# A change to a kernel

A Trainium2 kernel in raw Bass. Each change is traced through the code before it is run; then its result is given, and at the end why.

## The inputs

The reference program's inputs, by name, type and shape:

~~~text
x: float32 [2, 192, 64, 64]
L0_conv_w_qkv: float32 [576, 192]
L0_conv_b_qkv: float32 [576]
L0_conv_w_dw: float32 [576, 1, 3, 3]
L0_conv_b_dw: float32 [576]
L0_conv_w_proj: float32 [192, 192]
L0_conv_b_proj: float32 [192]
L0_conv_temperature: float32 [4, 1, 1]
L1_conv_ln_w: float32 [192]
L1_conv_ln_b: float32 [192]
L1_conv_Wq: float32 [192, 192]
L1_conv_Wk: float32 [192, 192]
L1_conv_Wv: float32 [192, 192]
L1_conv_w1: float32 [1]
L1_conv_w2: float32 [1]
~~~

## The kernel

This version passes the check below. Parts that the changes do not touch are left out, as marked.

~~~python
from contextlib import ExitStack
import concourse.bass as bass
from concourse import mybir
F32 = mybir.dt.float32
F16 = mybir.dt.float16
F32R = mybir.dt.float32r
ALU = mybir.AluOpType
ACT = mybir.ActivationFunctionType
AX_X = mybir.AxisListType.X
B, C, HH, WW = 2, 192, 64, 64
N = HH * WW
HEADS, HD = 4, 48
CT, CP = 2, 96
P = 128
HALF = 64
KR = HALF + HD
CH = 512
NCH = N // CH
KT = N // P
NB = 1024
NBL = N // NB
# ... lines 22 to 28 stand in the diff
MOVES = 16 * (4 + 4 + 2 + 4)
TILES_PAIR = 3
# ... lines 31 to 39 stand in the diff
    with ExitStack() as ctx:
        def sb(name, shape, dt=F32):
            return ctx.enter_context(nc.sbuf_tensor(name, shape, dt))
        def sem(name):
            return ctx.enter_context(nc.semaphore(name))
        NT = B * CT
        xin = sb("gn_x", [CP, NT, N])
        group = sb("gn_group", [CP, CP])
        stats = sb("gn_stats", [CP, NT, NCH, 6])
        mv = sb("gn_mv", [CP, NT, 2])
        mean = sb("gn_mean", [CP, NT])
        dev = sb("gn_dev", [CP, NT])
        var = sb("gn_var", [CP, NT])
        half = sb("gn_half", [CP, NT])
        y = sb("gn_y", [CP, NT])
# ... lines 55 to 65 left out
        with nc.Block() as block:
# ... lines 67 to 77 left out
            def _(pool):
# ... lines 79 to 81 left out
                pool.tensor_tensor(y[:, :], var[:, :], half[:, :], ALU.pow).then_inc(powed, 1)
# ... lines 83 to 89 left out
            def _(dve):
# ... lines 91 to 106 left out
                link(dve.tensor_tensor(dev[:, :], dev[:, :], dev[:, :], ALU.mult))
# ... lines 108 to 113 left out
                link(dve.scalar_tensor_tensor(out=t[:, :], in0=var[:, :], scalar=-0.5, in1=y[:, :], op0=ALU.mult, op1=ALU.mult))
                link(dve.tensor_tensor(t[:, :], t[:, :], y[:, :], ALU.mult))
                link(dve.scalar_tensor_tensor(out=y[:, :], in0=t[:, :], scalar=1.5, in1=y[:, :], op0=ALU.add, op1=ALU.mult))
                for i in range(NT):
                    dve.tensor_scalar(xin[:, i, :], xin[:, i, :], mean[:, i:i + 1], y[:, i:i + 1],
                                      ALU.subtract, ALU.mult).then_inc(z_made, 1)
class Uses:
    def __init__(self, base):
        self.base, self.n = base, 0
    def next(self):
        self.n += 1
        return self.base + self.n - 1, (self.n - 1) % 2
def layer0(nc, z_dram, w_qkv, vecs, temperature, consts, ss_dram, rn_dram, o_dram):
    with ExitStack() as ctx:
        def sb(name, shape, dt=F32):
            return ctx.enter_context(nc.sbuf_tensor(name, shape, dt))
        def psum(name, shape):
            return ctx.enter_context(nc.psum_tensor(name, shape, F32))
        def sem(name):
            return ctx.enter_context(nc.semaphore(name))
        ZS = 4
        z = sb("z", [CP, ZS, CT, CH])
        w = sb("w", [CP, TILES_PAIR, CT, P])
        vec = sb("vec", [P, TILES_PAIR, TAPS + 2])
        pad = sb("pad", [KR, PW, PW])
# ... lines 139 to 144 stand in the diff
        mhalf = sb("mhalf", [P, 2, KT])
        u = sb("u", [KR, NB])
        hi = sb("hi", [KR, 2, NB], F16)
        lo = sb("lo", [KR, 2, NB], F16)
        q_a = sb("q_a", [P, 2, N], F16)
        k_a = sb("k_a", [P, 2, N], F16)
        q_b = sb("q_b", [P, 2, N // 2], F16)
        k_b = sb("k_b", [P, 2, N], F16)
        vt = sb("vt", [P, 2, KT, HALF])
        prob = sb("prob", [P, PR, NB])
        acc_s = sb("acc_s", [P, CH])
        rden = sb("rden", [P, CH])
        o_s = sb("o_s", [P, 2, CH])
        ident = sb("ident", [P, P])
        ones_blk = sb("ones_blk", [P, P])
# ... lines 160 to 166 stand in the diff
        z_in = [sem(f"z_in{i}") for i in range(ZS)]
        w_in = [sem(f"w_in{i}") for i in range(TILES_PAIR)]
        const_in = sem("const_in")
        help_full = sem("help_full")
        help_free = sem("help_free")
        conv_op = sem("conv_op")
        sq_done = sem("sq_done")
        ss_out = sem("ss_out")
        ss_in = sem("ss_in")
        norm_asked = sem("norm_asked")
        powed = sem("powed")
        norm_op = sem("norm_op")
        rn_out = sem("rn_out")
        rn_in = sem("rn_in")
        unit_op = sem("unit_op")
        lo_done = sem("lo_done")
        split_in = [sem(f"split_in{i}") for i in range(2)]
        cur_set = sem("cur_set")
        scores = sem("scores")
        exped = sem("exped")
        pv_done = sem("pv_done")
        acc_free = sem("acc_free")
        o_op = sem("o_op")
        o_out = sem("o_out")
        o_stored = sem("o_stored")
# ... lines 192 to 197 stand in the diff
            @block.sync
            def _(sp):
                sp.dma_start(ident[:, :], consts["ident"]).then_inc(const_in, 16)
                sp.dma_start(ones_blk[:, :], consts["ones_blk"]).then_inc(const_in, 16)
                sp.dma_start(den_sel[:, :], consts["den_sel"]).then_inc(const_in, 16)
                sp.dma_start(temp[:, :], temperature.partition_broadcast(P)).then_inc(const_in, 16)
                def load_w(slot, tile):
                    sp.dma_start(w[:, slot, :, :].rearrange("p c (h o) -> p c h o", h=2)[:, :, :, 0:HD],
                                 w_qkv[tile]).then_inc(w_in[slot], 16)
                    for h in range(2):
                        sp.dma_start(vec[h * HALF:h * HALF + HD, slot, :], vecs[tile, h]).then_inc(w_in[slot], 16)
                def load_z(chunks, tile, batch, taken):
                    for c in chunks:
                        if taken is not None:
                            sp.wait_ge(help_full, taken + c % ZS)
                        sp.dma_start(z[:, c % ZS, :, :],
                                     z_dram[batch, :, c * CH:(c + 1) * CH].rearrange("(t p) n -> p t n", p=CP)
                                     ).then_inc(z_in[c % ZS], 16)
                def store_block(g, j):
                    sp.wait_ge(o_op, NBL * g + j + 2)
                    for h in range(2):
                        sp.dma_start(o_dram[g, :, j * NB + h * CH:j * NB + (h + 1) * CH],
                                     o_s[h * HALF:h * HALF + HD, j % 2, :]).then_inc(o_out, 16)
                    sp.wait_ge(o_out, 32 * (NBL * g + j + 1))
# ... lines 222 to 233 stand in the diff
                        sp.dma_start(sq[h * HALF:h * HALF + HD, :],
                                     rn_dram[h:h + 1, :].partition_broadcast(HD)).then_inc(rn_in, 16)
                def split_out(slot, k, scores_needed):
                    if scores_needed is not None:
                        sp.wait_ge(scores, scores_needed)
                    for c in range(4):
                        cols = slice(c * NB, (c + 1) * NB)
                        half = slice(c * CH, (c + 1) * CH)
                        sp.wait_ge(unit_op, 8 * k + 2 * c + 2)
                        for dst, src in ((q_a[0:HD], hi[0:HD]), (q_a[HD:2 * HD], hi[0:HD]), (k_a[0:HD], hi[HALF:KR]),
                                         (k_a[2 * HD:P], hi[HALF:HALF + REST])):
                            sp.dma_start(dst[:, slot, cols], src[:, c % 2, :]).then_inc(split_in[c % 2], 16)
                        for r in range(4):
                            sp.dma_start(k_b[r * REST:r * REST + TAIL, slot, cols], hi[HALF + REST:KR, c % 2, :]).then_inc(split_in[c % 2], 16)
                        sp.wait_ge(lo_done, 4 * k + c + 1)
                        for dst, src in ((k_a[HD:2 * HD], lo[HALF:KR]), (q_a[2 * HD:P], lo[0:REST])):
                            sp.dma_start(dst[:, slot, cols], src[:, c % 2, :]).then_inc(split_in[c % 2], 16)
                        for r in range(4):
                            sp.dma_start(q_b[r * REST:r * REST + TAIL, slot, half], lo[REST:HD, c % 2, (r % 2) * CH:(r % 2 + 1) * CH]
                                         ).then_inc(split_in[c % 2], 16)
                sp.sem_inc(o_stored, 2)
                sp.wait_ge(zero_set, 1)
                for t in range(TILES_PAIR):
                    load_w(t, t)
# ... lines 258 to 265 stand in the diff
                    base, g = USE_FIRST + i * USE_PAIR, 2 * i
                    if not last:
                        sp.wait_ge(conv_op, CONV_OPS * (3 * i + 2))
                        for t in range(2):
                            load_w(t, 3 * i + 3 + t)
# ... lines 271 to 277 stand in the diff
                    store_block(g, 2)
                    store_block(g, 3)
                    base, g = base + USE_EVEN, g + 1
                    if not last:
                        sp.wait_ge(conv_op, CONV_OPS * (3 * i + 3))
                        load_w(2, 3 * i + 5)
                        nxt = (i + 1) // 2
                        load_z(range(4), 3 * i + 3, nxt, base)
                        load_z(range(4, 8), 3 * i + 3, nxt, base + 1)
# ... lines 287 to 294 stand in the diff
                        split_out(0, g + 1, 2 * STEPS * g + 1)
                    store_block(g, 2)
                    store_block(g, 3)
                with sp.Fori(0, PAIRS - 1) as i:
                    pair(i, False)
                pair(PAIRS - 1, True)
            @block.gpsimd
            def _(pool):
# ... lines 303 to 308 stand in the diff
                pool.memset(vt[:, :, :, HD:HD + 1], 1.0).then_inc(vt_set, 1)
                def prepare(k, convs):
                    pool.wait_ge(conv_op, CONV_OPS * convs)
                    for c in range(4):
                        cols = slice(c * NB, (c + 1) * NB)
                        pool.tensor_tensor(sq[:, cols], qk[:, cols], qk[:, cols], ALU.mult).then_inc(sq_done, 1)
                    pool.wait_ge(norm_asked, k + 1)
                    pool.tensor_tensor(nry[:, :, :], nrm[:, :, :], mhalf[:, :, :], ALU.pow).then_inc(powed, 1)
                    for c in range(4):
# ... lines 318 to 323 stand in the diff
                    if not last:
                        prepare(2 * i + 2, 3 * i + 4)
                with pool.Fori(0, PAIRS - 1) as i:
                    pair(i, False)
                pair(PAIRS - 1, True)
            @block.scalar
            def _(act):
                def head(slot, g):
                    act.wait_ge(cur_set, g + 1)
                    for a in range(STEPS):
                        act.wait_ge(scores, 2 * (STEPS * g + a) + 2)
# ... lines 335 to 341 stand in the diff
                    head(1, 2 * i + 1)
                    head(0, 2 * i + 2)
                head(1, 2 * PAIRS - 1)
            @block.tensor
            def _(pe):
                def project(slot, tile, c, use):
                    n, bank = use
                    helper_free(n)
                    pe.wait_ge(z_in[c % ZS], 16 * (2 * tile + c // ZS + 1))
                    for t in range(CT):
                        ins = pe.matmul(ps_h[0:KR, bank, :], w[:, slot, t, 0:KR], z[:, c % ZS, t, :],
                                        start=(t == 0), stop=(t == CT - 1))
                    ins.then_inc(help_full, 1)
# ... lines 355 to 366 stand in the diff
                    for m4 in range(4):
                        m = q * 4 + m4
                        ins = pe.transpose(ps_h[:, bank, m4 * P:m4 * P + KR], vv[:, m * P:(m + 1) * P], ident[0:KR, 0:KR])
                    ins.then_inc(help_full, 1)
                def denominators(g, j, use):
                    n, bank = use
                    helper_free(n)
                    pe.wait_ge(acc_free, NBL * g + j + 3)
                    pe.matmul(ps_h[:, bank, :], den_sel[:, :], acc_s[:, :], start=True, stop=True).then_inc(help_full, 1)
                uses = Uses(0)
                pe.wait_ge(const_in, 16 * NCONST)
# ... lines 378 to 385 stand in the diff
                pe.wait_ge(conv_op, CONV_OPS * 2)
                for q in range(8):
                    transpose_v(q, uses.next())
                def score(slot, g, a):
                    if a == 0:
                        for c in range(2):
                            pe.wait_ge(split_in[c], MOVES * 2 * (g + 1))
                    for n in (a, a + 1):
                        j, m = n // KT, n % KT
                        pe.wait_ge(exped, STEPS * g + n + 1)
                        for h in range(2):
                            cols = slice(j * NB + h * CH, j * NB + (h + 1) * CH)
                            pe.matmul(ps_s[:, n % 2, h * CH:(h + 1) * CH], k_a[:, slot, m * P:(m + 1) * P],
                                      q_a[:, slot, cols], start=True, stop=False)
                    for n in (a, a + 1):
                        j, m = n // KT, n % KT
                        for h in range(2):
                            r = REST * (2 * (n % 2) + h)
                            pe.matmul(ps_s[:, n % 2, h * CH:(h + 1) * CH], k_b[r:r + TAIL, slot, m * P:(m + 1) * P],
                                      q_b[r:r + TAIL, slot, j * CH:(j + 1) * CH], start=False, stop=True).then_inc(scores, 1)
                def head(slot, g, base, prep, last=False):
                    uses = Uses(base)
                    def weigh(a):
                        j, m = a // KT, a % KT
                        pe.wait_ge(exped, STEPS * g + a + 3)
                        if m == 0:
                            pe.wait_ge(acc_free, NBL * g + j + 1)
                        for h in range(2):
                            ins = pe.matmul(ps_a[h * HALF:(h + 1) * HALF, j % 2, :], vt[:, slot, m, :],
                                            prob[:, a % PR, h * CH:(h + 1) * CH], start=(m == 0), stop=(m == KT - 1))
                        ins.then_inc(pv_done, 1)
                    for a in range(0, STEPS, 2):
                        if a + 2 < STEPS:
                            score(slot, g, a + 2)
                        elif not last:
                            score(1 - slot, g + 1, 0)
                        if a == 0:
                            pe.wait_ge(help_free, base - 1)
                        weigh(a)
                        weigh(a + 1)
                        for n in (a, a + 1):
                            j, m = n // KT, n % KT
                            prep(j, m, uses)
                            if j >= 1 and m == DEN_AT[j]:
                                denominators(g, j - 1, uses.next())
                    denominators(g, NBL - 1, uses.next())
                def even(i):
                    def prep(j, m, uses):
                        if j == 0 and m in range(3, 19, 2):
# ... lines 435 to 442 stand in the diff
                def odd(i, last):
                    def prep(j, m, uses):
                        if last:
                            return
                        if j == 0 and m in range(3, 19, 2):
# ... lines 448 to 455 stand in the diff
                            project(1, 3 * i + 4, m - 22, uses.next())
                        if j == 3 and m in range(16, 32, 2):
                            if m == 16:
                                pe.wait_ge(conv_op, CONV_OPS * (3 * i + 5))
                            transpose_v((m - 16) // 2, uses.next())
                    head(1, 2 * i + 1, USE_FIRST + i * USE_PAIR + USE_EVEN, prep, last)
                pe.wait_ge(help_free, USE_FIRST)
                score(0, 0, 0)
                with pe.Fori(0, PAIRS - 1) as i:
                    even(i)
                    odd(i, False)
                even(PAIRS - 1)
                odd(PAIRS - 1, True)
            @block.vector
            def _(dve):
                def full(n):
                    dve.wait_ge(help_full, n + 1)
                def evac_project(slot, c, use):
                    n, bank = use
                    full(n)
                    rows = slice(1 + c * ROWS, 1 + (c + 1) * ROWS)
                    dve.tensor_scalar(pad[:, rows, 1:WW + 1], ps_h[0:KR, bank, :].rearrange("p (r c) -> p r c", c=WW),
                                      vec[0:KR, slot, 0:1], None, ALU.add).then_inc(help_free, 1)
                def conv(slot, dst, tiles, n_free):
                    dve.wait_ge(help_free, n_free)
                    for tap in range(TAPS):
                        dy, dx = tap // 3, tap % 3
                        for h in range(2):
                            r0 = h * (HH // 2)
                            src = pad[:, r0 + dy:r0 + dy + HH // 2, dx:dx + WW]
                            out = dst[:, h * N // 2:(h + 1) * N // 2].rearrange("p (r c) -> p r c", c=WW)
                            if tap == 0:
                                ins = dve.tensor_scalar(out, src, vec[0:KR, slot, 1:2], vec[0:KR, slot, 10:11],
                                                        ALU.mult, ALU.add)
                            else:
                                dve.wait_ge(conv_op, CONV_OPS * tiles + 2 * tap + h - 1)
# ... lines 492 to 501 stand in the diff
                        dve.wait_ge(rn_out, 16 * k)
# ... lines 503 to 517 stand in the diff
                        cols = slice(c * NB, (c + 1) * NB)
                        if c >= 1:
                            dve.wait_ge(lo_done, 4 * k + c)
                        elif not (isinstance(k, int) and k == 0):
                            dve.wait_ge(lo_done, 4 * k)
                        for h in range(2):
                            r = slice(h * HALF, h * HALF + HD)
                            ins = dve.tensor_tensor(u[r, :], qk[r, cols], sq[r, cols], ALU.mult)
                        ins.then_inc(unit_op, 1)
                        dve.wait_ge(unit_op, 8 * k + 2 * c + 1)
                        if c >= 2 or not (isinstance(k, int) and k == 0):
                            dve.wait_ge(split_in[c % 2], MOVES * (2 * k + c // 2))
                        dve.tensor_copy(hi[:, c % 2, :], u[:, :]).then_inc(unit_op, 1)
                def evac_vt(slot, q, use):
                    n, bank = use
                    full(n)
                    dve.tensor_copy(vt[:, slot, q * 4:(q + 1) * 4, 0:HD],
                                    ps_h[:, bank, :].rearrange("p (m d) -> p m d", d=P)[:, :, slot * HALF:slot * HALF + HD]
                                    ).then_inc(help_free, 1)
                def set_cur(slot, g):
# ... lines 538 to 545 stand in the diff
                    dve.tensor_copy(acc_s[:, :], ps_a[:, j % 2, :]).then_inc(acc_free, 1)
                def finish(g, j, use):
                    n, bank = use
                    full(n)
                    dve.reciprocal(rden[:, :], ps_h[:, bank, :]).then_inc(help_free, 1)
                    dve.wait_ge(help_free, n + 1)
                    dve.wait_ge(o_stored, NBL * g + j + 1)
                    dve.tensor_tensor(o_s[:, j % 2, :], acc_s[:, :], rden[:, :], ALU.mult).then_inc(o_op, 1)
                dve.sem_inc(acc_free, 2)
                dve.sem_inc(o_op, 1)
                dve.wait_ge(const_in, 16 * NCONST)
                dve.tensor_scalar(tabs[:, :], temp[:, :], -1.0, None, ALU.mult).then_inc(vstep, 1)
# ... lines 558 to 583 stand in the diff
                    evac_vt(0, q, uses.next())
                def even(i):
                    uses = Uses(USE_FIRST + i * USE_PAIR)
                    g = 2 * i
                    set_cur(1, g + 1)
                    dve.wait_ge(w_in[2], 48 * (i + 1))
                    for c in range(8):
                        evac_project(2, c, uses.next())
# ... lines 592 to 599 stand in the diff
                    split(g + 1)
                    copy_acc(g, 2)
                    finish(g, 2, uses.next())
                    dve.wait_ge(pv_done, STEPS * g + 1)
                    for q in range(8):
                        evac_vt(1, q, uses.next())
                    copy_acc(g, 3)
                    finish(g, 3, uses.next())
                def odd(i, last):
                    uses = Uses(USE_FIRST + i * USE_PAIR + USE_EVEN)
                    g = 2 * i + 1
                    if not last:
                        set_cur(0, g + 1)
                        dve.wait_ge(w_in[0], 48 * (i + 2))
                        for c in range(8):
                            evac_project(0, c, uses.next())
                        conv(0, qk, 3 * i + 3, uses.base + uses.n)
# ... lines 617 to 624 stand in the diff
                        v_uses = uses.base + uses.n
                    copy_acc(g, 1)
                    finish(g, 1, uses.next())
                    if not last:
                        norms(g + 1)
                        conv(1, vv, 3 * i + 4, v_uses)
                        split(g + 1)
                    copy_acc(g, 2)
                    finish(g, 2, uses.next())
                    if not last:
                        dve.wait_ge(pv_done, STEPS * g + 1)
                        for q in range(8):
                            evac_vt(0, q, uses.next())
                    copy_acc(g, 3)
                    finish(g, 3, uses.next())
# ... lines 640 to 644 left out
def layer1(nc, x, o_dram, weights, consts, m_dram, r_dram, res_dram, q_dram, out):
    with ExitStack() as ctx:
        def sb(name, shape, dt=F32, scope=None):
            return (scope or ctx).enter_context(nc.sbuf_tensor(name, shape, dt))
        def psum(name, shape):
            return ctx.enter_context(nc.psum_tensor(name, shape, F32))
        def sem(name):
            return ctx.enter_context(nc.semaphore(name))
        QB = 1024
        NQ = N // QB
# ... lines 655 to 662 left out
        gp = sb("gp", [P, CT, N])
        g = gp[0:CP, :, :]
        prob = [gp[:, s, :] for s in range(2)]
        vb = sb("vb", [P, N])
        rn = sb("rn", [P, N])
# ... lines 668 to 689 left out
        sums = sb("sums", [P, 2, NQ])
# ... lines 691 to 693 left out
        with ExitStack() as first:
            xg = sb("xg", [CP, CT, N], F32, first)
# ... lines 696 to 698 left out
        kst = sb("kst", [P, RT, N], F32R)
# ... lines 700 to 742 left out
        exped = sem("exped1")
# ... lines 744 to 760 left out
        with nc.Block() as block:
            @block.sync
            def _(sp):
# ... lines 764 to 771 left out
                def image(b):
# ... lines 773 to 820 left out
                    def load_q(row, s):
                        sp.wait_ge(s_full, b * USE + PRO + NQ * (row - 1))
                        sp.dma_start(qs[:, s, :, :].bitcast(F32), q_dram[:, bass.ds(row * P, P)].rearrange("(t p) n -> p t n", p=P)
                                     ).then_inc(qs_in[s], 16)
                    def load_res(row, s):
                        sp.wait_ge(ot_stored, RB * b + row + 1)
                        sp.dma_start(res[:, s, :, :], res_dram[b, :, bass.ds(row * P, P)].rearrange("(t p) n -> p t n", p=CP)
                                     ).then_inc(res_in[s], 16)
                    def store(row, s):
                        sp.wait_ge(t_free, TR + turn(b, row + 1, -1) + 1)
                        sp.dma_start(out[b, :, bass.ds(row * P, P)].rearrange("(t p) n -> p t n", p=CP),
# ... lines 832 to 852 left out
                for b in range(B):
                    image(b)
            @block.gpsimd
            def _(pool):
# ... lines 857 to 859 left out
                pool.tensor_tensor(mix[:, 6:7], mix[:, 5:6], mhalf[:, 0:1], ALU.pow).then_inc(powed, 1)
                for b in range(B):
                    pool.wait_ge(pow_asked, 2 * b + 2)
                    pool.tensor_tensor(gst[:, 3, :], gst[:, 2, :], mhalf[0:CP, 0:CT], ALU.pow).then_inc(powed, 1)
# ... lines 864 to 868 left out
                    pool.tensor_tensor(ty[:, :], tv[:, :], mhalf[:, :], ALU.pow).then_inc(powed, 1)
# ... lines 870 to 873 left out
                    def squares(row):
                        for c in range(NQ):
                            cols = slice(c * QB, (c + 1) * QB)
                            pool.wait_ge(relued, NQ * (RB * b + row) + c + 1)
                            pool.tensor_tensor(rn[:, cols], rn[:, cols], rn[:, cols], ALU.mult).then_inc(squared, 1)
# ... lines 879 to 881 left out
            def _(act):
                act.wait_ge(const_in, 16 * NCONST)
                act.activation(mix[:, 0:2], mixw[:, :], ACT.Exp).then_inc(mix_exp, 1)
                for b in range(B):
# ... lines 886 to 921 left out
                    def exp_piece(row, s, c):
                        if c == 0:
                            act.wait_ge(mx_op, 2 * (RB * b + row) + 2)
                        act.activation(prob[s][:, c * QB:(c + 1) * QB], vb[:, c * QB:(c + 1) * QB], ACT.Exp,
                                       bias=nbias[:, s:s + 1], scale=mix[:, 6:7],
                                       accum_out=sums[:, s, c:c + 1]).then_inc(exped, 1)
# ... lines 928 to 947 left out
            def _(pe):
# ... lines 949 to 956 left out
                for b in range(B):
# ... lines 958 to 1061 left out
            def _(dve):
# ... lines 1063 to 1073 left out
                mix_step(dve.reciprocal(mix[:, 3:4], mix[:, 2:3]))
                mix_step(dve.tensor_scalar(mix[:, 4:6], mix[:, 0:2], mix[:, 3:4], None, ALU.mult))
# ... lines 1076 to 1078 left out
                mix_step(dve.scalar_tensor_tensor(out=mtmp[:, 0:1], in0=mix[:, 5:6], scalar=-0.5, in1=mix[:, 6:7], op0=ALU.mult, op1=ALU.mult))
                mix_step(dve.tensor_tensor(mtmp[:, 1:2], mtmp[:, 0:1], mix[:, 6:7], ALU.mult))
                mix_step(dve.scalar_tensor_tensor(out=mix[:, 6:7], in0=mtmp[:, 1:2], scalar=1.5, in1=mix[:, 6:7], op0=ALU.add, op1=ALU.mult))
                mix_step(dve.tensor_tensor(mix[:, 7:8], mix[:, 5:6], mix[:, 6:7], ALU.mult))
                dve.wait_ge(f_full, 1)
                dve.tensor_scalar(wqk[:, :, :], ps_o[0:CP, 0:CT * C].rearrange("p (t c) -> p t c", t=CT), mix[0:CP, 7:8], None,
                                  ALU.mult).then_inc(wqk_set, 1)
                for b in range(B):
# ... lines 1087 to 1116 left out
                    stat_step(dve.tensor_tensor(gst[:, 1, :], gst[:, 1, :], gst[:, 1, :], ALU.mult))
# ... lines 1118 to 1122 left out
                    stat_step(dve.scalar_tensor_tensor(out=gst[:, 4, :], in0=gst[:, 2, :], scalar=-0.5, in1=gst[:, 3, :],
                                                       op0=ALU.mult, op1=ALU.mult))
                    stat_step(dve.tensor_tensor(gst[:, 4, :], gst[:, 4, :], gst[:, 3, :], ALU.mult))
                    dve.scalar_tensor_tensor(out=gst[:, 3, :], in0=gst[:, 4, :], scalar=1.5, in1=gst[:, 3, :],
                                             op0=ALU.add, op1=ALU.mult).then_inc(g_ready, 1)
                    dve.wait_ge(g_ready, b + 1)
                    for t in range(CT):
                        dve.tensor_scalar(g[:, t, :], xg[:, t, :], gst[:, 0, t:t + 1], gst[:, 3, t:t + 1],
                                          ALU.subtract, ALU.mult).then_inc(g_made, 1)
# ... lines 1132 to 1150 left out
                    dve.scalar_tensor_tensor(out=tt[:, :], in0=tv[:, :], scalar=-0.5, in1=ty[:, :],
                                             op0=ALU.mult, op1=ALU.mult).then_inc(tok, 1)
                    dve.wait_ge(tok, TOK * b + 1)
                    dve.tensor_tensor(tt[:, :], tt[:, :], ty[:, :], ALU.mult).then_inc(tok, 1)
                    dve.wait_ge(tok, TOK * b + 2)
                    dve.scalar_tensor_tensor(out=ty[:, :], in0=tt[:, :], scalar=1.5, in1=ty[:, :],
                                             op0=ALU.add, op1=ALU.mult).then_inc(tok, 2)
# ... lines 1158 to 1169 left out
                    for c in range(NCH):
                        cols = slice(c * CH, (c + 1) * CH)
                        for t in range(CT):
                            dve.scalar_tensor_tensor(out=g[:, t, cols], in0=g[:, t, cols], scalar=pvec[:, t, 1:2],
                                                     in1=rn[0:CP, cols], op0=ALU.mult, op1=ALU.mult).then_inc(ln_op, 1)
# ... lines 1175 to 1180 left out
                    def take_piece(row, s, c):
                        dve.wait_ge(s_full, b * USE + PRO + NQ * row + c + 1)
                        if b or not isinstance(row, int) or row:
                            dve.wait_ge(exped, NQ * (RB * b + row - 1) + c + 1)
                        dve.tensor_scalar(vb[:, c * QB:(c + 1) * QB], ps_s[:, c % 2, :], 1.0, None, ALU.mult, ALU.max,
                                          accum_out=mx[:, s, c:c + 1]).then_inc(s_free, 1)
                    def maximum(row, s):
# ... lines 1188 to 1190 left out
                        dve.tensor_scalar(nbias[:, s:s + 1], nbias[:, s:s + 1], mix[:, 6:7], None, ALU.mult).then_inc(mx_op, 1)
                    def coefficient(row, s):
                        at = 3 * (RB * b + row)
                        dve.wait_ge(exped, NQ * (RB * b + row) + NQ)
                        dve.tensor_reduce(coef[:, s:s + 1], sums[:, s, :], AX_X, ALU.add).then_inc(c_op, 1)
                        dve.wait_ge(c_op, at + 1)
                        dve.reciprocal(coef[:, s:s + 1], coef[:, s:s + 1]).then_inc(c_op, 1)
                        dve.wait_ge(c_op, at + 2)
                        dve.tensor_scalar(coef[:, s:s + 1], coef[:, s:s + 1], mix[:, 4:5], None, ALU.mult).then_inc(c_op, 1)
                        dve.wait_ge(c_op, at + 3)
                    def combine(row, s, c):
                        cols = slice(c * QB, (c + 1) * QB)
                        dve.wait_ge(squared, NQ * (RB * b + row) + c + 1)
                        dve.scalar_tensor_tensor(out=prob[s][:, cols], in0=prob[s][:, cols], scalar=coef[:, s:s + 1],
                                                 in1=rn[:, cols], op0=ALU.mult, op1=ALU.add).then_inc(p_made, 1)
# ... lines 1206 to 1256 left out
def build(nc, a, out):
    consts = {k: a[k] for k in ("group", "mean", "ident", "ones_blk", "den_sel")}
    z_dram = nc.dram_tensor("z_scratch", [B, C, N], F32, kind="Internal").ap()
    ss_dram = nc.dram_tensor("ss_scratch", [2, N], F32, kind="Internal").ap()
    rn_dram = nc.dram_tensor("rn_scratch", [2, N], F32, kind="Internal").ap()
    o_dram = nc.dram_tensor("o_scratch", [B * HEADS, HD, N], F32, kind="Internal").ap()
    m_dram = nc.dram_tensor("m_scratch", [1, N], F32, kind="Internal").ap()
    r_dram = nc.dram_tensor("r_scratch", [1, N], F32, kind="Internal").ap()
    res_dram = nc.dram_tensor("res_scratch", [B, C, N], F32, kind="Internal").ap()
    q_dram = nc.dram_tensor("q_scratch", [4 * C, N], F32, kind="Internal").ap()
    group_norm_and_store(nc, a["x"], consts, z_dram)
    layer0(nc, z_dram, a["w_qkv"], a["vecs"], a["temperature"], consts, ss_dram, rn_dram, o_dram)
    o_by_image = o_dram.rearrange("(b h) d n -> b (h d) n", b=B)
    layer1(nc, a["x"], o_by_image, {k: a[k] for k in ("wp", "wq", "wk", "wv", "pvec", "mix")}, consts, m_dram, r_dram,
           res_dram, q_dram, out)
def kernel(x, L0_conv_w_qkv, L0_conv_b_qkv, L0_conv_w_dw, L0_conv_b_dw, L0_conv_w_proj, L0_conv_b_proj,
# ... lines 1273 to 1288 left out
    temperature = np.asarray(L0_conv_temperature).reshape(1, HEADS)
# ... lines 1290 to 1292 left out
    block_of = np.where(rows % HALF < HD, rows // HALF, -1)
    inputs = {
        "x": np.asarray(x).reshape(B, C, N),
# ... lines 1296 to 1307 left out
        "ones_blk": ((block_of[:, None] == block_of[None, :]) & (block_of[:, None] >= 0)).astype(f),
        "den_sel": (rows[:, None] == (rows[None, :] // HALF) * HALF + HD).astype(f),
# ... lines 1310 to 1316 left out
    out = nc.dram_tensor("out", [B, C, N], F32, kind="ExternalOutput").ap()
    build(nc, aps, out)
    result = run_bass_kernel_spmd(nc, [arrays], core_ids=[0])
    return result.results[0]["out"].reshape(B, C, HH, WW)
~~~

## The check

Each version is built for the chip and then run in the instruction-level simulator with its race detector on. The run must end, and the outputs must be finite and agree with the reference within bounds. A version can fail by a data race, a semaphore race, a deadlock, NaN or inf, wrong values, a read of memory that it has not written, or a refusal by the build. The simulator fills memory that was never written with NaN and refuses most reads of bytes that still belong to an earlier tile. The race detector takes semaphore waits and drains, with what follows from them, as order. Queue order serves between TensorE's matmuls and transposes, except in the row-tile case below; on another engine it does not order a compute instruction's write after an earlier compute instruction's read, whatever the distance. It also counts as data races, when nothing orders them, two engines on one PSUM bank and 32-partition quadrant, reads included; two matmuls from different row tiles of one tiling mode into one bank and quadrant; and two Pool instructions in which different Q7 cores both read or both write the same 16 partitions, the cores being counted from each operand's start partition. A wait on an engine's compute instruction covers its earlier compute instructions. Most reads of SBUF or PSUM bytes last written under another tensor's name are refused, padding included.

## Change 1, to the kernel above

~~~diff
--- before.py
+++ after.py
@@ -22,7 +22,8 @@
 ROWS = CH // WW
 TAPS = 9
 PW = WW + 2
-SPLIT = 4096.0
+SPLIT = 256.0
+ROOT = 16.0
 SAFE = 60.0
 REST = P - 2 * HD
 TAIL = HD - REST
@@ -31,9 +32,10 @@
 PR = 4
 PAIRS = B * HEADS // 2
 CONV_OPS = 2 * TAPS
-USE_FIRST = 8 + 8 + 8 + 8
-USE_EVEN = 8 + 8 + 8 + 4
-USE_ODD = 8 + 8 + 8 + 8 + 4
+SUM_M = 32
+USE_FIRST = 8 + 2 + 8 + 8
+USE_EVEN = 8 + 2 + 8 + 4
+USE_ODD = 8 + 2 + 8 + 8 + 4
 USE_PAIR = USE_EVEN + USE_ODD
 DEN_AT = {1: 12, 2: 4, 3: 4}
 def group_norm_and_store(nc, x, consts, z_dram):
@@ -139,6 +141,7 @@
         qk = sb("qk", [KR, N])
         vv = sb("vv", [KR, N])
         sq = sb("sq", [KR, N])
+        ss = sb("ss", [P, 2, CH])
         nrm = sb("nrm", [P, 2, KT])
         nry = sb("nry", [P, 2, KT])
         nrt = sb("nrt", [P, 2, KT])
@@ -160,7 +163,11 @@
         den_sel = sb("den_sel", [P, P])
         temp = sb("temp", [P, B * HEADS])
         tabs = sb("tabs", [P, B * HEADS])
-        cur = sb("cur", [P, 2, 2])
+        half_t = sb("half_t", [P, B * HEADS])
+        root = sb("root", [P, B * HEADS])
+        alpha = sb("alpha", [P, B * HEADS, 2])
+        cura = sb("cura", [P, 2])
+        cur = sb("cur", [P, 2])
         ps_s = psum("ps_s", [P, 2, NB])
         ps_a = psum("ps_a", [P, 2, CH])
         ps_h = psum("ps_h", [P, 2, CH])
@@ -192,6 +199,8 @@
         zero_set = sem("zero_set")
         vt_set = sem("vt_set")
         vstep = sem("vstep")
+        root_asked = sem("root_asked")
+        rooted = sem("rooted")
         STEPS = NBL * KT
         NCONST = 4
         with nc.Block() as block:
@@ -222,12 +231,14 @@
                     sp.sem_inc(o_stored, 1)
                 def sums_out(free_needed, k):
                     sp.wait_ge(help_free, free_needed)
-                    for h in range(2):
-                        sp.dma_start(ss_dram[h:h + 1, :], sq[h * HALF:h * HALF + 1, :]).then_inc(ss_out, 16)
-                    sp.wait_ge(ss_out, 32 * k + 32)
+                    for q in range(2):
+                        for h in range(2):
+                            sp.dma_start(ss_dram[h:h + 1, q * N // 2:(q + 1) * N // 2].rearrange("o (c n) -> (o c) n", c=4),
+                                         ss[h * (SUM_M - 1)::SUM_M, q, :]).then_inc(ss_out, 16)
+                    sp.wait_ge(ss_out, 64 * k + 64)
                     sp.dma_start(nrm[:, :, :], ss_dram.rearrange("h (p t) -> p h t", p=P)).then_inc(ss_in, 16)
                 def norms_out(k):
-                    sp.wait_ge(norm_op, 4 * k + 4)
+                    sp.wait_ge(norm_op, 5 * k + 5)
                     sp.dma_start(rn_dram.rearrange("h (p t) -> p h t", p=P), nry[:, :, :]).then_inc(rn_out, 16)
                     sp.wait_ge(rn_out, 16 * k + 16)
                     for h in range(2):
@@ -258,8 +269,8 @@
                 load_z(range(4), 0, 0, None)
                 load_z(range(4, 8), 0, 0, 1)
                 load_z(range(4), 1, 0, 5)
-                sums_out(16, 0)
-                load_z(range(4, 8), 1, 0, 17)
+                sums_out(10, 0)
+                load_z(range(4, 8), 1, 0, 11)
                 norms_out(0)
                 split_out(0, 0, None)
                 def pair(i, last):
@@ -271,7 +282,7 @@
                     load_z(range(4), 3 * i + 2, i // 2, base - 11)
                     load_z(range(4, 8), 3 * i + 2, i // 2, base + 1)
                     store_block(g, 0)
-                    sums_out(base + 17, g + 1)
+                    sums_out(base + 11, g + 1)
                     store_block(g, 1)
                     norms_out(g + 1)
                     split_out(1, g + 1, 2 * STEPS * g + 1)
@@ -287,8 +298,8 @@
                         load_z(range(4), 3 * i + 4, nxt, base + 5)
                     store_block(g, 0)
                     if not last:
-                        sums_out(base + 17, g + 1)
-                        load_z(range(4, 8), 3 * i + 4, nxt, base + 18)
+                        sums_out(base + 11, g + 1)
+                        load_z(range(4, 8), 3 * i + 4, nxt, base + 12)
                     store_block(g, 1)
                     if not last:
                         norms_out(g + 1)
@@ -303,6 +314,7 @@
                 pool.memset(w[:, :, :, :], 0.0)
                 pool.memset(vec[:, :, :], 0.0).then_inc(zero_set, 1)
                 pool.memset(pad[:, :, :], 0.0).then_inc(zero_set, 1)
+                pool.memset(half_t[:, :], 0.5)
                 pool.memset(mhalf[:, :, :], -0.5).then_inc(zero_set, 1)
                 pool.memset(vt[:, :, :, HD:HALF], 0.0).then_inc(vt_set, 1)
                 pool.wait_ge(vt_set, 1)
@@ -318,6 +330,8 @@
                         pool.wait_ge(unit_op, 8 * k + 2 * c + 2)
                         pool.tensor_tensor(lo[:, c % 2, :], u[:, :], hi[:, c % 2, :], ALU.subtract).then_inc(lo_done, 1)
                 pool.wait_ge(zero_set, 3)
+                pool.wait_ge(root_asked, 1)
+                pool.tensor_tensor(root[:, :], root[:, :], half_t[:, :], ALU.pow).then_inc(rooted, 1)
                 prepare(0, 1)
                 def pair(i, last):
                     prepare(2 * i + 1, 3 * i + 3)
@@ -335,7 +349,7 @@
                         if a >= PR or not isinstance(g, int) or g > 0:
                             act.wait_ge(pv_done, STEPS * g + a - PR + 1)
                         act.activation(prob[:, a % PR, :], ps_s[:, a % 2, :], ACT.Exp,
-                                       bias=cur[:, slot, 1:2], scale=cur[:, slot, 0:1]).then_inc(exped, 1)
+                                       bias=cur[:, slot:slot + 1], scale=1.0 / SPLIT).then_inc(exped, 1)
                 act.sem_inc(exped, 2)
                 head(0, 0)
                 with act.Fori(0, PAIRS - 1) as i:
@@ -355,12 +369,14 @@
                 def helper_free(n):
                     if not isinstance(n, int) or n >= 2:
                         pe.wait_ge(help_free, n - 1)
-                def sums(c, k, use):
+                def sums(q, k, use):
                     n, bank = use
                     helper_free(n)
-                    pe.wait_ge(sq_done, 4 * k + c // 2 + 1)
-                    pe.matmul(ps_h[0:KR, bank, :], ones_blk[0:KR, 0:KR], sq[:, c * CH:(c + 1) * CH],
-                              start=True, stop=True).then_inc(help_full, 1)
+                    pe.wait_ge(sq_done, 4 * k + 2 * q + 2)
+                    for c in range(4):
+                        ins = pe.matmul(ps_h[c * SUM_M:(c + 1) * SUM_M, bank, :], ones_blk[0:KR, HALF - SUM_M + 1:HALF + 1],
+                                        sq[:, (4 * q + c) * CH:(4 * q + c + 1) * CH], start=True, stop=True)
+                    ins.then_inc(help_full, 1)
                 def transpose_v(q, use):
                     n, bank = use
                     helper_free(n)
@@ -378,8 +394,8 @@
                 pe.wait_ge(w_in[0], 48)
                 for c in range(8):
                     project(0, 0, c, uses.next())
-                for c in range(8):
-                    sums(c, 0, uses.next())
+                for q in range(2):
+                    sums(q, 0, uses.next())
                 pe.wait_ge(w_in[1], 48)
                 for c in range(8):
                     project(1, 1, c, uses.next())
@@ -435,8 +451,8 @@
                             if m == 3:
                                 pe.wait_ge(w_in[2], 48 * (i + 1))
                             project(2, 3 * i + 2, (m - 3) // 2, uses.next())
-                        if j == 1 and m in range(14, 30, 2):
-                            sums((m - 14) // 2, 2 * i + 1, uses.next())
+                        if j == 1 and m in (18, 22):
+                            sums((m - 18) // 4, 2 * i + 1, uses.next())
                         if j == 3 and m in range(8, 24, 2):
                             transpose_v((m - 8) // 2, uses.next())
                     head(0, 2 * i, USE_FIRST + i * USE_PAIR, prep)
@@ -448,8 +464,8 @@
                             if m == 3:
                                 pe.wait_ge(w_in[0], 48 * (i + 2))
                             project(0, 3 * i + 3, (m - 3) // 2, uses.next())
-                        if j == 1 and m in range(14, 22):
-                            sums(m - 14, 2 * i + 2, uses.next())
+                        if j == 1 and m in (18, 20):
+                            sums((m - 18) // 2, 2 * i + 2, uses.next())
                         if j == 1 and m in range(22, 30):
                             if m == 22:
                                 pe.wait_ge(w_in[1], 48 * (i + 2))
@@ -492,10 +508,10 @@
                                 ins = dve.scalar_tensor_tensor(out=out, in0=src, scalar=vec[0:KR, slot, 1 + tap:2 + tap],
                                                                in1=out, op0=ALU.mult, op1=ALU.add)
                             ins.then_inc(conv_op, 1)
-                def evac_sums(c, use):
+                def evac_sums(q, use):
                     n, bank = use
                     full(n)
-                    dve.tensor_copy(sq[:, c * CH:(c + 1) * CH], ps_h[0:KR, bank, :]).then_inc(help_free, 1)
+                    dve.tensor_copy(ss[:, q, :], ps_h[:, bank, :]).then_inc(help_free, 1)
                 def norms(k):
                     dve.wait_ge(ss_in, 16 * k + 16)
                     if not (isinstance(k, int) and k == 0):
@@ -503,15 +519,17 @@
                     dve.tensor_scalar(nrm[:, :, :], nrm[:, :, :], 1e-24, None, ALU.max).then_inc(norm_asked, 1)
                     dve.wait_ge(norm_asked, k + 1)
                     dve.wait_ge(powed, k + 1)
+                    dve.tensor_copy(cura[:, :], alpha[:, bass.ds(k, 1), :].rearrange("p o h -> p (o h)"))
                     dve.scalar_tensor_tensor(out=nrt[:, :, :], in0=nrm[:, :, :], scalar=-0.5, in1=nry[:, :, :],
                                              op0=ALU.mult, op1=ALU.mult).then_inc(norm_op, 1)
-                    dve.wait_ge(norm_op, 4 * k + 1)
+                    dve.wait_ge(norm_op, 5 * k + 1)
                     dve.tensor_tensor(nrt[:, :, :], nrt[:, :, :], nry[:, :, :], ALU.mult).then_inc(norm_op, 1)
-                    dve.wait_ge(norm_op, 4 * k + 2)
+                    dve.wait_ge(norm_op, 5 * k + 2)
                     dve.scalar_tensor_tensor(out=nry[:, :, :], in0=nrt[:, :, :], scalar=1.5, in1=nry[:, :, :],
                                              op0=ALU.add, op1=ALU.mult).then_inc(norm_op, 1)
-                    dve.wait_ge(norm_op, 4 * k + 3)
-                    dve.tensor_scalar(nry[:, :, :], nry[:, :, :], SPLIT, None, ALU.mult).then_inc(norm_op, 1)
+                    dve.wait_ge(norm_op, 5 * k + 3)
+                    for h in range(2):
+                        dve.tensor_scalar(nry[:, h, :], nry[:, h, :], cura[:, h:h + 1], None, ALU.mult).then_inc(norm_op, 1)
                 def split(k):
                     dve.wait_ge(rn_in, 32 * k + 32)
                     for c in range(4):
@@ -538,8 +556,7 @@
                     dve.wait_ge(vstep, 4)
                     if not (isinstance(g, int) and g == 0):
                         dve.wait_ge(exped, STEPS * (g - 1) + 3)
-                    dve.tensor_copy(cur[:, slot, 0:1], temp[:, bass.ds(g, 1)])
-                    dve.tensor_copy(cur[:, slot, 1:2], tabs[:, bass.ds(g, 1)]).then_inc(cur_set, 1)
+                    dve.tensor_copy(cur[:, slot:slot + 1], tabs[:, bass.ds(g, 1)]).then_inc(cur_set, 1)
                 def copy_acc(g, j):
                     dve.wait_ge(pv_done, STEPS * g + KT * (j + 1))
                     dve.wait_ge(o_op, NBL * g + j + 1)
@@ -558,26 +575,33 @@
                 dve.wait_ge(vstep, 1)
                 dve.tensor_tensor(tabs[:, :], tabs[:, :], temp[:, :], ALU.max).then_inc(vstep, 1)
                 dve.wait_ge(vstep, 2)
+                dve.tensor_scalar(root[:, :], tabs[:, :], 1e-30, None, ALU.max).then_inc(root_asked, 1)
                 dve.tensor_scalar(tabs[:, :], tabs[:, :], -1.0, SAFE, ALU.mult, ALU.add).then_inc(vstep, 1)
                 dve.wait_ge(vstep, 3)
-                dve.tensor_scalar(tabs[:, :], tabs[:, :], 0.0, None, ALU.min)
-                dve.tensor_scalar(temp[:, :], temp[:, :], 1.0 / (SPLIT * SPLIT), None, ALU.mult).then_inc(vstep, 1)
+                dve.tensor_scalar(tabs[:, :], tabs[:, :], 0.0, None, ALU.min).then_inc(vstep, 1)
                 set_cur(0, 0)
                 dve.memset(u[:, :], 0.0).then_inc(vstep, 1)
                 dve.wait_ge(vstep, 5)
+                dve.wait_ge(rooted, 1)
+                dve.tensor_scalar(alpha[:, :, 1], root[:, :], ROOT, None, ALU.mult)
+                dve.reciprocal(root[:, :], root[:, :]).then_inc(vstep, 1)
+                dve.wait_ge(vstep, 6)
+                dve.scalar_tensor_tensor(out=alpha[:, :, 0], in0=temp[:, :], scalar=SPLIT / ROOT, in1=root[:, :],
+                                         op0=ALU.mult, op1=ALU.mult).then_inc(vstep, 1)
+                dve.wait_ge(vstep, 7)
                 dve.wait_ge(zero_set, 2)
                 uses = Uses(0)
                 dve.wait_ge(w_in[0], 48)
                 for c in range(8):
                     evac_project(0, c, uses.next())
                 conv(0, qk, 0, 8)
-                for c in range(8):
-                    evac_sums(c, uses.next())
+                for q in range(2):
+                    evac_sums(q, uses.next())
                 dve.wait_ge(w_in[1], 48)
                 for c in range(8):
                     evac_project(1, c, uses.next())
                 norms(0)
-                conv(1, vv, 1, 24)
+                conv(1, vv, 1, 18)
                 split(0)
                 dve.wait_ge(vt_set, 2)
                 for q in range(8):
@@ -592,8 +616,8 @@
                     conv(2, qk, 3 * i + 2, uses.base + uses.n)
                     copy_acc(g, 0)
                     finish(g, 0, uses.next())
-                    for c in range(8):
-                        evac_sums(c, uses.next())
+                    for q in range(2):
+                        evac_sums(q, uses.next())
                     copy_acc(g, 1)
                     finish(g, 1, uses.next())
                     norms(g + 1)
@@ -617,8 +641,8 @@
                     copy_acc(g, 0)
                     finish(g, 0, uses.next())
                     if not last:
-                        for c in range(8):
-                            evac_sums(c, uses.next())
+                        for q in range(2):
+                            evac_sums(q, uses.next())
                         dve.wait_ge(w_in[1], 48 * (i + 2))
                         for c in range(8):
                             evac_project(1, c, uses.next())
~~~

### Trace

1. Hunks in order.
 - `SPLIT` 256, `ROOT` 16, `SUM_M` 32; use counts become 26, 22+8=30 per half pair pattern (`USE_FIRST`, `USE_EVEN`, `USE_ODD`).
 - New SBUF `ss`, `half_t`, `root`, `alpha`, `cura`; `cur` loses a dimension; new semaphores `root_asked`, `rooted`.
 - `sums_out` stores from `ss` with four DMAs; `norms_out` waits for 5k+5.
 - SP thresholds 10, 11, base+11, base+12.
 - Pool sets `half_t` and takes the square root of `root` in place.
 - ACT takes an immediate scale and a one-column bias.
 - PE `sums` packs four column tiles in one bank of `ps_h`, twice per head.
 - DVE `evac_sums`, `norms`, `set_cur` and the prologue on `tabs`, `root`, `alpha` change.

2. Use counts. The prologue has 8 projections, 2 sums, 8 projections and 8 transposes: 26. Even has 8+2+8+4=22. Odd has 8+2+8+8+4=30. All equal the constants. In even, uses base+0..7 project, base+8 is the first `denominators` (j=1, m=12), and the sums at m=18 and 22 are base+9 and base+10. `sums_out(base + 11, g + 1)` therefore sees both evacuated. Odd has sums at m=18, 20, then projections from base+11 at m=22.

3. z loads. `load_z(range(4, 8), 1, 0, 11)`: slot 0 was last read by use 10, whose completion makes `help_full` 11. The unchanged `base - 11` gives 15 for i=0, which is the completion of use 14, chunk 4 of tile 1. For later pairs it gives odd use 18, the last projection. In odd, `base + 12` is the completion of use base+11. `conv(1, vv, 1, 18)` matches 8+2+8. These hold.

4. PE packing. `ones_blk[0:KR, 33:65]` gives 32 columns. Column 33 belongs to block 0 and lands on the tile's row 0; column 64 belongs to block 1 and lands on row 31. Output quadrants are 0-31, 32-63, 64-95, 96-127. Each `start=True` matmul clears only its own bank and quadrant, as the Trainium skill's PSUM page states. All four contract over the same 112 rows, so only the column tile differs. `sq_done` at 4k+2q+2 covers columns up to (2q+2)*1024, equal to (4q+4)*512.

5. `ss` stores. `ss[h * 31::32, q, :]` selects partitions 0, 32, 64, 96 for h=0 and 31, 63, 95, 127 for h=1. `evac_sums` writes all 128 rows before them. Each DMA writes 2048 values into its own quarter of `ss_dram`, and four times 16 is the 64 awaited. Could the next `evac_sums` overwrite `ss` too soon? `norms` waits on `ss_in`, whose DMA is issued after `ss_out` is full, so no.

6. `norms`. The increments are 1, 1, 1 and then 2 from the loop: five, matching 5k+5. The copy into `cura` has no increment, but the wait for 5k+1 on a later DVE instruction covers it. Is overwriting `cura` at k+1 ordered after its reads at k? `dve.wait_ge(rn_out, 16 * k)` depends on a DMA issued after SP waited for the previous five increments. Closed. `alpha` index k reaches 7 of 8 at most.

7. Pool. `half_t` is set before the `mhalf` memset that brings `zero_set` to 3, and Pool waits for 3. `root` passes from DVE by `root_asked`, and back by `rooted`. Pool's operands are in SBUF. No cycle arises: DVE asks before it waits.

8. DVE prologue, first part. After `dve.wait_ge(vstep, 2)`:
 `dve.tensor_scalar(root[:, :], tabs[:, :], 1e-30, None, ALU.max).then_inc(root_asked, 1)` reads `tabs`.
 The very next DVE instruction is `dve.tensor_scalar(tabs[:, :], tabs[:, :], -1.0, SAFE, ALU.mult, ALU.add).then_inc(vstep, 1)`, which writes the same 8 columns of `tabs`. Is there a wait between them? No `root_asked` wait exists on DVE, and the last wait was `vstep` 2, met by the instruction before the read. The check says queue order outside TensorE does not order a write after an earlier read, whatever the distance. Pool's wait on `root_asked` comes back to DVE only through `rooted`, after this write. This pair is unordered.

9. DVE prologue, second part. After `vstep` 5 and `rooted` 1:
 `dve.tensor_scalar(alpha[:, :, 1], root[:, :], ROOT, None, ALU.mult)` reads `root` and has no increment.
 `dve.reciprocal(root[:, :], root[:, :]).then_inc(vstep, 1)` follows at once and writes `root`. The wait for 6 comes only after the reciprocal. This is a second write after read with nothing between. The later read for `alpha[:, :, 0]` is ordered by `vstep` 6, and readers of `alpha` by `vstep` 7.

10. Could an equivalent order already be accepted elsewhere? `finish` rewrites `rden` only after `copy_acc` has waited on `o_op`; `split` rewrites `u` only after `lo_done`; `norms` rewrites `nrt` after `rn_out`. The surrounding code supplies a wait for each such pair, and nothing there removes the suspicion of steps 8 and 9.

11. Values and space. alpha0 times alpha1 is temp*(256/16)*16=256*temp, and ACT divides by `SPLIT`, 256, so the scores keep their scale. `max` with 1e-30 keeps the reciprocal finite. Printed buffers of `layer0` come to 203,620 bytes per partition, below the about 208 KiB of the SBUF page by about 9 KiB. The grouping `o (c n) -> (o c) n` has a size-one `o`, so its addresses form one regular stride of 512.

12. Weighing. Counts, packing and numbers hold. The unordered pair on `tabs` is reached first, in the prologue and independently of the schedule; the pair on `root` is a second. The forecast is a data race reported on SBUF.

Verdict before the run: it fails with a data race (chance of passing: 5 in 100).

### Result

The version passed the check. It also gave the right result on a Trainium2 chip.

## Why change 1 passed

A near version deadlocked:

~~~text
DeadlockException: Deadlock detected!
simulate(): machine quiescent with 25 timeline(s) still parked — deadlock:
  core 0 I-1045: parked on SemWait { wait: SyncWait { sync_type: semaphore, id: 131, ant_name: Some("unit_op"), wait_mode: sem_ge_imm, wait_value: Some(2), wait_reg: None }, receive_overhead_ns: 35 }
  core 0 I-1147: parked on SemWait { wait: SyncWait { sync_type: semaphore, id: 136, ant_name: Some("scores"), wait_mode: sem_ge_imm, wait_value: Some(2), wait_reg: None }, receive_overhead_ns: 8 }
[cut]
~~~

From that version to this one:

~~~diff
--- before.py
+++ after.py
@@ -602,5 +602,5 @@
                     evac_project(1, c, uses.next())
                 norms(0)
-                conv(1, vv, 1, 24)
+                conv(1, vv, 1, 18)
                 split(0)
                 dve.wait_ge(vt_set, 2)
~~~

The easiest place to break was the absolute `help_free` count. The sums now take 2 helper uses instead of 8, so before the second convolution DVE has made 8+2+8 = 18 increments, and `conv(1, vv, 1, 18)` waits for exactly 18.

The near version kept `conv(1, vv, 1, 24)`. The six missing increments could only come from `evac_vt`, which stands later in the same DVE queue, after `split(0)`. DVE therefore parked on its own future work. The message fits: `unit_op` never reaches 2 because `split(0)` is never reached, and Pool's `lo` step and SP's `split_out` both wait for that value. The wait for `scores` 2 is likely ACT's first head, since PE's scores need the split copies.

The four matmuls share a bank but write four different quadrants; PSUM bits are cleared per bank and quadrant, as the Trainium skill's PSUM page states. `cura` is rewritten only after `rn_out` has reached 16k.

Two DVE write-after-read pairs, on `tabs` and on `root`, have no printed wait between them, yet the run reported nothing. That disagrees with the check's rule as worded, and the printed code does not settle why. For the chip, the skill's VectorE page says an unheld next op may start before the DRAIN ends, so the correct chip run is evidence, not proof.

The deciding rule is that a queue cannot wait for increments issued behind it; the count and the place of `evac_vt` behind the wait come from the code.

The trace in hindsight. The forecast was wrong. Steps 8 and 9 took two adjacent DVE pairs, such as `dve.tensor_scalar(root[:, :], tabs[:, :], 1e-30, None, ALU.max)` followed by the in-place rewrite of `tabs`, and step 12 forecast a report from them, leaving 5 chances in 100 of passing. They correctly noted that no wait separates them, but assumed the detector must flag them. The passing version contains both pairs, and neither was reported. Nothing printed would have shown this exemption; the worded rule favoured the trace, so only its near certainty was unsupported.

Step 10 also proves nothing: that other buffers have waits does not show that these pairs need one.

The real risk was closed, but thinly. Step 3 says `conv(1, vv, 1, 18)` "matches 8+2+8", which is correct, yet does not ask who would supply a larger count. The other counts stand on recount: 26, 22 and 30 uses, five `norm_op` increments, 64 for `ss_out`, and 203,620 bytes.

To carry over. When a change alters how many helper uses a phase takes, recount every absolute wait on the shared semaphore, and check that the increments it needs are not issued behind it on the same queue.
